# Rescheduling the first normalisation, the attention, node and expert slots against the levels of the edge sort

A Trainium2 kernel in raw Bass, reviewed for correctness before it was run.

## The reference

~~~python
import numpy as np
import jax
import jax.numpy as jnp
def _softmax(x, axis=-1):
    return jax.nn.softmax(x, axis=axis)
def _gelu(x):
    return jax.nn.gelu(x, approximate=True)
def _silu(x):
    return jax.nn.silu(x)
def _sigmoid(x):
    return jax.nn.sigmoid(x)
def _layernorm(x, axis=-1, eps=1e-05):
    m = jnp.mean(x, axis=axis, keepdims=True)
    v = jnp.var(x, axis=axis, keepdims=True)
    return (x - m) / jnp.sqrt(v + eps)
def _scatter_add(tgt, idx, src, axis=0):
    return tgt.at[idx].add(src)
def _segment_sum(src, seg, n):
    return jax.ops.segment_sum(src, seg, n)
kernel_name = 'mk_audio_tower_d1_tok_audfeat256_r4_2c658f'
def setup_inputs(seed: int=0):
    np.random.seed(seed)
    _w = jnp.asarray
    def _rec_inputs():
        import jax
        import jax.numpy as jnp
        _rk = jax.random.key(seed)
        x = -0.000154596 + 0.999967 * jax.random.normal(jax.random.fold_in(_rk, 1), (128, 256, 64), jnp.float32)
        return x
    x = _rec_inputs()
    def _L0_tok_setup():
        import jax, jax.numpy as jnp
        import numpy as np
        N, L, F = (32, 4096, 64)
        POOL = 4
        key = jax.random.key(seed)
        k1, k2 = jax.random.split(key)
        x = jax.random.normal(k1, (N, L, F), dtype=jnp.float32)
        W = jax.random.normal(k2, (F, F), dtype=jnp.float32) * (1.0 / np.sqrt(F))
        return {'x': x, 'W': W, 'pool_size': POOL}
    _L0_tok_all = _L0_tok_setup()
    _L0_tok_in = {k: v for k, v in _L0_tok_all.items() if k in ('W',)}
    del _L0_tok_all
    def _L0_attn_setup():
        import jax, jax.numpy as jnp
        import numpy as np
        F = 64
        key = jax.random.key(seed)
        ks = jax.random.split(key, 6)
        s = 1.0 / np.sqrt(F)
        x = jax.random.normal(ks[0], (16, 256, F), dtype=jnp.float32)
        W_alpha = jax.random.uniform(ks[1], (F, F), minval=-s, maxval=s, dtype=jnp.float32)
        W_beta = jax.random.uniform(ks[2], (F, F), minval=-s, maxval=s, dtype=jnp.float32)
        W_unary = jax.random.uniform(ks[3], (F, F), minval=-s, maxval=s, dtype=jnp.float32)
        b_unary = jax.random.uniform(ks[4], (F,), minval=-s, maxval=s, dtype=jnp.float32)
        W_r = jax.random.uniform(ks[5], (F, F), minval=-s, maxval=s, dtype=jnp.float32)
        return {'x': x, 'W_alpha': W_alpha, 'W_beta': W_beta, 'W_unary': W_unary, 'b_unary': b_unary, 'W_r': W_r}
    _L0_attn_all = _L0_attn_setup()
    _L0_attn_in = {k: v for k, v in _L0_attn_all.items() if k in ('W_alpha', 'W_beta', 'W_unary', 'b_unary', 'W_r')}
    del _L0_attn_all
    def _L0_ffn_setup():
        import jax, jax.numpy as jnp
        import numpy as np
        B, N, D = (16, 1024, 64)
        NUM_EXPERTS, TOP_K, HEADS = (4, 2, 4)
        N_EDGES = 262144
        LN_EPS = 1e-05
        def _layernorm(x, g, b):
            mu = x.mean(-1, keepdims=True)
            var = ((x - mu) ** 2).mean(-1, keepdims=True)
            return (x - mu) * jax.lax.rsqrt(var + LN_EPS) * g + b
        def _forward(x, edge_index, W_gat, att_src, att_dst, b_gat, ln_gamma, ln_beta, W1, b1, W2, b2):
            Bc, Nc, Dc = x.shape
            M = Bc * Nc
            x_flat = x.reshape(M, Dc)
            h = (x_flat @ W_gat).reshape(M, HEADS, NUM_EXPERTS)
            loops = jnp.arange(M, dtype=edge_index.dtype)
            src = jnp.concatenate([edge_index[0], loops])
            dst = jnp.concatenate([edge_index[1], loops])
            a_src = (h * att_src).sum(-1)
            a_dst = (h * att_dst).sum(-1)
            e = jax.nn.leaky_relu(a_src[src] + a_dst[dst], negative_slope=0.2)
            e_max = jax.ops.segment_max(e, dst, num_segments=M)
            ee = jnp.exp(e - e_max[dst])
            denom = jax.ops.segment_sum(ee, dst, num_segments=M)
            alpha = ee / (denom[dst] + 1e-16)
            msg = h[src] * alpha[:, :, None]
            agg = jax.ops.segment_sum(msg, dst, num_segments=M).reshape(M, HEADS * NUM_EXPERTS) + b_gat
            scores = _layernorm(agg, ln_gamma, ln_beta).reshape(M, HEADS, NUM_EXPERTS).mean(1)
            scores = scores.reshape(Bc, Nc, NUM_EXPERTS)
            topk_s, topk_i = jax.lax.top_k(scores, TOP_K)
            w = jax.nn.softmax(topk_s, axis=-1)
            out = jnp.zeros_like(x)
            for ei in range(NUM_EXPERTS):
                g = jnp.where(topk_i == ei, w, 0.0).sum(-1)
                hh = jax.nn.gelu(x @ W1[ei] + b1[ei], approximate=False)
                out = out + g[..., None] * (hh @ W2[ei] + b2[ei])
            return out
        key = jax.random.key(seed)
        ks = jax.random.split(key, 8)
        s = 0.05
        return {'x': jax.random.normal(ks[0], (B, N, D), jnp.float32), 'W_gat': jax.random.normal(ks[1], (D, HEADS * NUM_EXPERTS), jnp.float32) * s, 'att_src': jax.random.normal(ks[2], (HEADS, NUM_EXPERTS), jnp.float32) * s, 'att_dst': jax.random.normal(ks[3], (HEADS, NUM_EXPERTS), jnp.float32) * s, 'b_gat': jnp.zeros((HEADS * NUM_EXPERTS,), jnp.float32), 'ln_gamma': jnp.ones((HEADS * NUM_EXPERTS,), jnp.float32), 'ln_beta': jnp.zeros((HEADS * NUM_EXPERTS,), jnp.float32), 'W1': jax.random.normal(ks[4], (NUM_EXPERTS, D, 2 * D), jnp.float32) * s, 'b1': jnp.zeros((NUM_EXPERTS, 2 * D), jnp.float32), 'W2': jax.random.normal(ks[5], (NUM_EXPERTS, 2 * D, D), jnp.float32) * s, 'b2': jnp.zeros((NUM_EXPERTS, D), jnp.float32), 'edge_index': jax.random.randint(ks[6], (2, N_EDGES), 0, B * N, jnp.int32)}
    _L0_ffn_all = _L0_ffn_setup()
    _L0_ffn_in = {k: v for k, v in _L0_ffn_all.items() if k in ('W_gat', 'att_src', 'att_dst', 'b_gat', 'ln_gamma', 'ln_beta', 'W1', 'b1', 'W2', 'b2', 'edge_index')}
    del _L0_ffn_all
    return {'x': x, 'L0_tok_W': _L0_tok_in['W'], 'L0_attn_W_alpha': _L0_attn_in['W_alpha'], 'L0_attn_W_beta': _L0_attn_in['W_beta'], 'L0_attn_W_unary': _L0_attn_in['W_unary'], 'L0_attn_b_unary': _L0_attn_in['b_unary'], 'L0_attn_W_r': _L0_attn_in['W_r'], 'L0_ffn_W_gat': _L0_ffn_in['W_gat'], 'L0_ffn_att_src': _L0_ffn_in['att_src'], 'L0_ffn_att_dst': _L0_ffn_in['att_dst'], 'L0_ffn_b_gat': _L0_ffn_in['b_gat'], 'L0_ffn_ln_gamma': _L0_ffn_in['ln_gamma'], 'L0_ffn_ln_beta': _L0_ffn_in['ln_beta'], 'L0_ffn_W1': _L0_ffn_in['W1'], 'L0_ffn_b1': _L0_ffn_in['b1'], 'L0_ffn_W2': _L0_ffn_in['W2'], 'L0_ffn_b2': _L0_ffn_in['b2'], 'L0_ffn_edge_index': _L0_ffn_in['edge_index']}
def reference(x, L0_tok_W, L0_attn_W_alpha, L0_attn_W_beta, L0_attn_W_unary, L0_attn_b_unary, L0_attn_W_r, L0_ffn_W_gat, L0_ffn_att_src, L0_ffn_att_dst, L0_ffn_b_gat, L0_ffn_ln_gamma, L0_ffn_ln_beta, L0_ffn_W1, L0_ffn_b1, L0_ffn_W2, L0_ffn_b2, L0_ffn_edge_index):
    import jax
    import jax.numpy as jnp
    def _L0_tok_ref(x, W, pool_size):
        import jax, jax.numpy as jnp
        import numpy as np
        N, L, F = (32, 4096, 64)
        POOL = 4
        n, l, f = x.shape
        lc = l - l % pool_size
        xw = x[:, :lc, :].reshape(n, lc // pool_size, pool_size, f)
        raw = jnp.einsum('nlpf,fg->nlpg', xw, W)
        att = jax.nn.softmax(raw, axis=-2)
        return jnp.sum(xw * att, axis=-2)
    def _L0_attn_ref(x, W_alpha, W_beta, W_unary, b_unary, W_r):
        import jax, jax.numpy as jnp
        import numpy as np
        F = 64
        B, N, _ = x.shape
        alpha = jnp.einsum('bnf,gf->bng', x, W_alpha)
        beta = jnp.einsum('bnf,gf->bng', x, W_beta)
        unary = jnp.einsum('bnf,gf->bng', x, W_unary) + b_unary
        scores = jnp.einsum('bif,bjf->bij', alpha, beta)
        scores = scores * (1.0 - jnp.eye(N, dtype=x.dtype))
        att = jnp.einsum('bij,bjf->bif', scores, unary) / N
        out = jnp.einsum('bif,gf->big', att, W_r) + x
        return out
    def _L0_ffn_ref(x, W_gat, att_src, att_dst, b_gat, ln_gamma, ln_beta, W1, b1, W2, b2, edge_index):
        import jax, jax.numpy as jnp
        import numpy as np
        B, N, D = (16, 1024, 64)
        NUM_EXPERTS, TOP_K, HEADS = (4, 2, 4)
        N_EDGES = 262144
        LN_EPS = 1e-05
        def _layernorm(x, g, b):
            mu = x.mean(-1, keepdims=True)
            var = ((x - mu) ** 2).mean(-1, keepdims=True)
            return (x - mu) * jax.lax.rsqrt(var + LN_EPS) * g + b
        def _forward(x, edge_index, W_gat, att_src, att_dst, b_gat, ln_gamma, ln_beta, W1, b1, W2, b2):
            Bc, Nc, Dc = x.shape
            M = Bc * Nc
            x_flat = x.reshape(M, Dc)
            h = (x_flat @ W_gat).reshape(M, HEADS, NUM_EXPERTS)
            loops = jnp.arange(M, dtype=edge_index.dtype)
            src = jnp.concatenate([edge_index[0], loops])
            dst = jnp.concatenate([edge_index[1], loops])
            a_src = (h * att_src).sum(-1)
            a_dst = (h * att_dst).sum(-1)
            e = jax.nn.leaky_relu(a_src[src] + a_dst[dst], negative_slope=0.2)
            e_max = jax.ops.segment_max(e, dst, num_segments=M)
            ee = jnp.exp(e - e_max[dst])
            denom = jax.ops.segment_sum(ee, dst, num_segments=M)
            alpha = ee / (denom[dst] + 1e-16)
            msg = h[src] * alpha[:, :, None]
            agg = jax.ops.segment_sum(msg, dst, num_segments=M).reshape(M, HEADS * NUM_EXPERTS) + b_gat
            scores = _layernorm(agg, ln_gamma, ln_beta).reshape(M, HEADS, NUM_EXPERTS).mean(1)
            scores = scores.reshape(Bc, Nc, NUM_EXPERTS)
            topk_s, topk_i = jax.lax.top_k(scores, TOP_K)
            w = jax.nn.softmax(topk_s, axis=-1)
            out = jnp.zeros_like(x)
            for ei in range(NUM_EXPERTS):
                g = jnp.where(topk_i == ei, w, 0.0).sum(-1)
                hh = jax.nn.gelu(x @ W1[ei] + b1[ei], approximate=False)
                out = out + g[..., None] * (hh @ W2[ei] + b2[ei])
            return out
        return _forward(x, edge_index, W_gat, att_src, att_dst, b_gat, ln_gamma, ln_beta, W1, b1, W2, b2)
    h = _L0_tok_ref(x, L0_tok_W, 4)
    h = h + _L0_attn_ref(_layernorm(h, axis=-1), L0_attn_W_alpha, L0_attn_W_beta, L0_attn_W_unary, L0_attn_b_unary, L0_attn_W_r)
    h = h + _L0_ffn_ref(_layernorm(h, axis=-1), L0_ffn_W_gat, L0_ffn_att_src, L0_ffn_att_dst, L0_ffn_b_gat, L0_ffn_ln_gamma, L0_ffn_ln_beta, L0_ffn_W1, L0_ffn_b1, L0_ffn_W2, L0_ffn_b2, L0_ffn_edge_index)
    return h
_drawn_inputs = setup_inputs
def setup_inputs(seed=0):
    import zlib
    import numpy as np
    out = dict(_drawn_inputs(seed))
    spreads = {'L0_ffn_b_gat': (0.0, 2.0),
     'L0_ffn_ln_gamma': (1.0, 0.6),
     'L0_ffn_ln_beta': (0.0, 0.8),
     'L0_ffn_b1': (0.0, 0.649),
     'L0_ffn_b2': (0.0, 0.1)}
    factors = {'L0_attn_b_unary': 4.192,
     'L0_ffn_att_src': 64.0,
     'L0_ffn_att_dst': 183.183,
     'L0_ffn_W_gat': 4.577}
    for name, (base, spread) in spreads.items():
        noise = np.random.default_rng([zlib.crc32(name.encode()), seed]).standard_normal(out[name].shape)
        drawn = base * np.exp(spread * noise) if base else spread * noise
        out[name] = jnp.asarray(drawn.astype(out[name].dtype))
    for name, factor in factors.items():
        out[name] = (out[name] * factor).astype(out[name].dtype)
    return out
~~~

## The kernel before

This version passed the check below.

Parts that the change does not touch are left out, as marked.

~~~python
import numpy as np
from contextlib import ExitStack
import concourse.bass as bass
from concourse import mybir
F32 = mybir.dt.float32
I32 = mybir.dt.int32
BF16 = mybir.dt.bfloat16
ALU = mybir.AluOpType
ACT = mybir.ActivationFunctionType
AX = mybir.AxisListType
def audio_tower(nc, x, tok_w, w_alpha, w_beta, w_unary, b_unary, w_r, w_gat, att_src, att_dst,
                b_gat, ln_gamma, ln_beta, w1, b1, w2, b2, edges, out):
    P = 128
    B, L, F = x.shape
    POOL = 4
    SEQ = L // POOL
    M = B * SEQ
    TILES = M // P
    E = edges.shape[1]
    W = E // P
    HALF = W // 2
    NE, _, HID = w1.shape
    HEADS = att_src.shape[0]
    HC = HEADS * NE
    ROW = HC + HEADS
    EXT = HC + 2 * HEADS
    EPS = 1e-5
    BIG = 1e30
    SRC_BITS = M.bit_length() - 1
    NODE = 1 << (2 * SRC_BITS + 2)
    FAR = 1 << (2 * SRC_BITS + 1)
    TILE_BIT = SRC_BITS + P.bit_length() - 1
    LOG_W, LOG_E = W.bit_length() - 1, E.bit_length() - 1
    STEP = 512
    HEADS_N = E // STEP
    C = 32
    HC2 = C // 2
    CHUNK = P * C
    MAX_CHUNKS = E // CHUNK
    PAD = 64
    OUTC = HEADS + HEADS + HC
    SUMS = HEADS + HC
    NS = TILES + 1
    RING = 4
    GA = 4
    GB = 4
    NB = TILES // GB
    GE = 8
    NG = TILES // GE
    sorted_rows = nc.dram_tensor("sorted_rows", (HEADS_N, STEP), F32).ap()
    sorted_padded = nc.dram_tensor("sorted_padded", (PAD + E + CHUNK,), F32).ap()
    table = nc.dram_tensor("table", (M, ROW), F32).ap()
    inject = nc.dram_tensor("inject", (E + M, HEADS), F32).ap()
    results = nc.dram_tensor("results", (E, OUTC), F32).ap()
    with ExitStack() as ctx:
        def sb(name, shape, dt=F32):
            return ctx.enter_context(nc.sbuf_tensor(name, shape, dt))
        def sem(name):
            return ctx.enter_context(nc.semaphore(name))
# ... lines 60 to 188 left out
        HPP = HEADS_N // P
# ... lines 190 to 201 left out
        pt = [ctx.enter_context(nc.psum_tensor(f"pt{i}", [P, 1024], F32)) for i in range(4)]
        names = """weights_in edges_in frames_in0 frames_in1 lane_ready ident_ready mask_ready
            node_ready zeros_ready prep_pe prep_act prep_dve v_chain sorted_ops turned up_done down_done
            hi_ready frames_free frames_t_done frames_t_ready logits_done logits_free shifted pool_exp
            pool_steps pool_max pooled p_chain norm_var norm_sd norm_done x_t_done x_t_ready t_done t_ready
            score_done score_ready score_masked att_done att_ready attn_added ext_x_done
            ext_x_ready ext_done ext_ready hidden_done hidden_ready expert_done expert_ready
# ... lines 209 to 213 left out
        S = {n: sem(n) for n in names}
# ... lines 215 to 227 left out
        block = ctx.enter_context(nc.Block())
        IN_ROW = LOG_W - 1
        IN_ROW_OPS = 4 * IN_ROW * (IN_ROW + 1) // 2
        def level_start(k):
            ops, cur = IN_ROW_OPS, (IN_ROW * (IN_ROW + 1) // 2) % 2
            for j in range(LOG_W, k):
                if j == LOG_W:
                    ops += 2 + 4 * (LOG_W - 1)
                    cur = (cur + 1 + LOG_W) % 2
                else:
                    ops += 4 * (j - LOG_W) + 2 + 12 + 28
                    cur = (cur + j - LOG_W - 1 + 4 + 7) % 2
            return ops, cur
        def level_down(k):
            ops, cur = level_start(k)
            return ops + 4 * (k - LOG_W) + 2 + 12, (cur + k - LOG_W - 1 + 4) % 2
        SORT_OPS, SORT_END = level_start(LOG_E + 1)
        def half(buf, i):
            return sort[buf][:, i * HALF:(i + 1) * HALF]
        def pairs(ap, s):
            return ap.rearrange("p (a t s) -> p a t s", t=2, s=s)
        NORM_LEVEL = LOG_W + 5
        none = range(0)
        ATTENTION = {12: (range(0, 2), range(2, 5)), 13: (range(5, 7), range(7, 10)),
                     14: (range(10, 13), range(13, 16)), 15: (range(16, NB + 3), none)}
        NODES = {16: (range(0, 5), range(5, NG + 1))}
        EXPERT = {17: (range(0, 3), range(3, 5)), 18: (range(5, 8), range(8, 10))}
        N_WEIGHTS = 19 + 3 * NE
        LAST_SLOTS = range(10, NE * NG + 1)
        GATHERS = HC2 * 16
        slots = [S[f"row_in{i}"] for i in range(RING)]
        @block.sync
        def _(sp):
            words = edges.rearrange("t (p w) -> p t w", p=P)
            sp.dma_start(sort[0][:].bitcast(I32), words[:, 1, :]).then_inc(S["edges_in"], 16)
            sp.dma_start(sort[1][:].bitcast(I32), words[:, 0, :]).then_inc(S["edges_in"], 16)
            n_w = 0
            for dst, src in (
                (tok_w2[0:F, 0:F], tok_w), (tok_w2[F:P, F:P], tok_w), (wa[:], w_alpha), (wb[:], w_beta),
                (wu[:, 0:F], w_unary), (wu[:, F:F + 1], b_unary.rearrange("(f a) -> f a", a=1)),
                (wr[:], w_r), (w_ext[:, 0:HC], w_gat),
                (att_col[:, 0:1], att_src.rearrange("h (c a) -> (h c) a", a=1)),
                (att_col[:, 1:2], att_dst.rearrange("h (c a) -> (h c) a", a=1)),
            ):
                if n_w == 0:
                    sp.wait_ge(S["zeros_ready"], 2)
                sp.dma_start(dst, src).then_inc(S["weights_in"], 16)
                n_w += 1
            assert n_w == 10
            sp.dma_start(b2_row[:, 0, :], b2.rearrange("(a e) f -> a (e f)", a=1)).then_inc(S["b2_in"], 16)
            fr = x.rearrange("b (s w) f -> (b s) (w f)", w=POOL).rearrange("(t p) c -> p t c", p=P)
            with sp.Fori(0, TILES // GA // 2) as k:
                for s in range(2):
                    sp.wait_ge(S["frames_free"], 2 * k + s + 1)
                    sp.dma_start(frames[s], fr[:, bass.ds((2 * k + s) * GA, GA), :])\
                      .then_inc(S[f"frames_in{s}"], 16)
            for dst, src in (
# ... lines 285 to 291 left out
            for i in range(3):
                for e in range(NE):
                    sp.dma_start(b2_rows[i:i + 1, e], b2_part[:, i, e].unsqueeze(1).broadcast_to([1, GE, F]))\
                      .then_inc(S["weights_in"], 16)
            flat = inject.rearrange("e h -> (e h)")
# ... lines 297 to 300 left out
            for i in range(16):
                n = E // 16
                sp.dma_start(results[i * n:(i + 1) * n, :].rearrange("(p c) o -> p (c o)", p=P)
                             .rearrange("p (r z) -> p r z", z=512),
                             zeros[:, 0:512].unsqueeze(1).broadcast_to([P, n * OUTC // P // 512, 512]))\
                  .then_inc(S["results_zero"], 16)
            sp.dma_start(sorted_padded[0:PAD].rearrange("(p c) -> p c", p=PAD), zeros[0:PAD, 0:1])\
# ... lines 308 to 313 left out
            sp.dma_start(sorted_padded[PAD:PAD + E].rearrange("(p c) -> p c", p=P), done[:])\
              .then_inc(S["srt_out"], 16)
            sp.wait_ge(S["ext_ready"], NG)
            sp.dma_start(table.rearrange("(t p) c -> p t c", p=P), ext[:, :, 0:ROW]).then_inc(S["table_out"], 16)
            sp.wait_ge(S["table_out"], 16)
# ... lines 319 to 362 left out
        def _(pool):
# ... lines 364 to 379 left out
            CHAIN = ch.n + 3
# ... lines 381 to 391 left out
            A_OPS = 3
            with pool.Fori(0, TILES // GA // 2) as k:
                for s in range(2):
# ... lines 395 to 401 left out
                    ch.link(g.tensor_tensor(fr, fr, lg, ALU.mult))
                    g.tensor_tensor(xn[:, mine, :], tr[:, :, 0], tr[:, :, 1], ALU.add).then_inc(S["pooled"], 1)
                    ch.link(g.tensor_tensor(lg[:, :, 0:2], fr[:, :, 0:2], fr[:, :, 2:4], ALU.add))
                    assert ch.n == A_OPS
                    g.tensor_tensor(h[:, mine, :], lg[:, :, 0], lg[:, :, 1], ALU.add).then_inc(S["pooled"], 1)
                    pool.wait_ge(S["pooled"], 2 * i + 2)
                    pool.sem_inc(S["frames_free"], 1)
            pool.wait_ge(S["norm_done"], 1)
            with pool.Fori(0, NB // 2) as k:
                for r in range(2):
# ... lines 412 to 422 left out
            def fetch(cls):
                for t in range(NS):
                    n = cls * NS + t
                    if n >= RING:
                        pool.wait_ge(S["row_used"], n - RING + 1)
                    g.indirect_dma_start(ring[n % RING], None, sorted_rows,
                                         bass.IndirectOffsetOnAxis(ap=row_i[:, cls, t:t + 1], axis=0))\
                     .then_inc(slots[n % RING], 16)
            pool.wait_ge(S["srt_out"], 32)
            pool.wait_ge(S["row_idx"], 1)
            fetch(0)
            pool.wait_ge(S["zero_out"], 16 * 16)
            pool.wait_ge(S["ext_ready"], NG)
            pool.wait_ge(S["scatter_ready"], 1)
            for t in range(TILES):
                g.indirect_dma_start(inject, bass.IndirectOffsetOnAxis(ap=start_i[:, t:t + 1], axis=0),
                                     ext[:, t, ROW:EXT], None).then_inc(S["scattered"], 16)
            pool.wait_ge(S["table_out"], 16)
            chunks = pool.value_load(chunks_i[0:1, 0:1], min_val=1, max_val=MAX_CHUNKS)
            with pool.Fori(0, chunks) as k:
# ... lines 443 to 445 left out
                ):
                    hold(pool, ready, k + 1)
                    hold(pool, free, 2 * k + 2)
                    for c in range(HC2):
                        g.indirect_dma_start(rows[:, c, :], None, table,
                                             bass.IndirectOffsetOnAxis(ap=idx[:, c:c + 1], axis=0))\
                         .then_inc(S[landed], 16)
            fetch(1)
            hold(pool, "res_out", 16 * chunks + 16)
            for t in range(TILES):
                g.indirect_dma_start(ends[:, t, :], None, results,
                                     bass.IndirectOffsetOnAxis(ap=end_i[:, t:t + 1], axis=0))\
                 .then_inc(S["ends_in"], 16)
        @block.scalar
        def _(act):
            a = nc.scalar
            def copy(dst, src, **kw):
                return a.activation(dst, src, ACT.Copy, **kw)
            act.wait_ge(S["prep_pe"], 1)
            copy(w_score[:], pt[0][0:F, 0:F]).then_inc(S["prep_act"], 1)
            copy(wr_t[:], pt[0][0:F, 128:128 + F]).then_inc(S["prep_act"], 1)
            copy(wg_t[:], pt[0][0:HC, 256:256 + F]).then_inc(S["prep_act"], 1)
            act.wait_ge(S["prep_pe"], 2)
            copy(w_value[:], pt[1][0:F + 1, 0:F], scale=1.0 / SEQ).then_inc(S["prep_act"], 1)
            copy(w_ext[:, HC:EXT], pt[1][0:F, 128:128 + 2 * HEADS]).then_inc(S["prep_act"], 1)
            with act.Fori(0, TILES // GA // 2) as k:
                for s in range(2):
                    i = 2 * k + s
                    act.wait_ge(S["frames_t_done"], i + 1)
                    copy(frames_t[s].rearrange("p a b -> p (a b)"), pt[2 * s][:]).then_inc(S["frames_t_ready"], 1)
                    lg = logits[s].rearrange("p a b c -> p (a b c)")
                    act.wait_ge(S["shifted"], i + 1)
                    a.activation(lg, lg, ACT.Exp).then_inc(S["pool_exp"], 1)
            def root(n):
                act.wait_ge(S["norm_var"], n)
                a.activation(stat[:, 1], stat[:, 1], ACT.Sqrt).then_inc(S["norm_sd"], 1)
            root(1)
            def turned(k):
                ops, cur = level_start(k)
                for i in range(2):
                    act.wait_ge(S["sorted_ops"], ops - 2 * (1 - i))
                    copy(half(1 - cur, i), half(cur, i), scale=turn[:, k - LOG_W:k - LOG_W + 1])\
                        .then_inc(S["turned"], 1)
            turned(LOG_W)
            def attention_slot(j):
                if j < NB:
                    act.wait_ge(S["x_t_done"], j + 1)
                    copy(x_t[j % 3][0:F, :], pt[2][0:F, 0:GB * P]).then_inc(S["x_t_ready"], 1)
                if 0 <= j - 1 < NB:
                    n = j - 1
                    act.wait_ge(S["t_done"], n + 1)
                    copy(t_t[n % 2], pt[2][0:F, 512:512 + GB * P]).then_inc(S["t_ready"], 1)
                    copy(value[n % 3].rearrange("p a b -> p (a b)"), pt[3][:, 512:512 + GB * F])\
                        .then_inc(S["t_ready"], 1)
                if 0 <= j - 2 < NB:
                    n = j - 2
                    act.wait_ge(S["score_done"], n + 1)
                    copy(score[n % 2].rearrange("p a b -> p (a b)"), pt[3][:, 0:GB * P])\
                        .then_inc(S["score_ready"], 1)
                if 0 <= j - 3 < NB:
                    n = j - 3
                    act.wait_ge(S["att_done"], n + 1)
                    if n >= 2:
                        act.wait_ge(S["attn_added"], n - 1)
                    copy(attended[n % 2].rearrange("p a b -> p (a b)"), pt[3][:, 768:768 + GB * F])\
                        .then_inc(S["att_ready"], 1)
            def nodes_slot(j):
                if j < NG:
                    act.wait_ge(S["ext_x_done"], j + 1)
                    copy(xn2_t[:, j * GE * P:(j + 1) * GE * P], pt[2][0:F, :]).then_inc(S["ext_x_ready"], 1)
                if j >= 1:
                    act.wait_ge(S["ext_done"], j)
                    copy(ext[:, (j - 1) * GE:j * GE, :],
                         pt[3][:, 512:512 + GE * EXT].rearrange("p (t c) -> p t c", c=EXT))\
                        .then_inc(S["ext_ready"], 1)
            def expert_slot(j):
                if j < NE * NG:
                    e = j % NE
                    act.wait_ge(S["hidden_done"], j + 1)
                    a.activation(hidden[j % 2], pt[2][:], ACT.Gelu, bias=b1_s[:, e:e + 1])\
                     .then_inc(S["hidden_ready"], 1)
                if j >= 1:
                    g, e = divmod(j - 1, NE)
                    act.wait_ge(S["expert_done"], j)
                    copy(experts[:, g * GE:(g + 1) * GE, e, :],
                         pt[3][:, 0:GE * F].rearrange("p (t f) -> p t f", f=F)).then_inc(S["expert_ready"], 1)
            def beside(k, part):
                for j in ATTENTION.get(k, (none, none))[part]:
                    attention_slot(j)
                for j in NODES.get(k, (none, none))[part]:
                    nodes_slot(j)
                for j in EXPERT.get(k, (none, none))[part]:
                    expert_slot(j)
            for k in range(LOG_W + 1, LOG_E + 1):
                if k == NORM_LEVEL:
                    root(2)
                    act.wait_ge(S["norm_done"], 2)
                    act.wait_ge(S["weights_in"], 16 * N_WEIGHTS)
                turned(k)
                cur = level_start(k)[1]
                d = 2 ** (k - LOG_W - 1)
                n = k - LOG_W - 1
                for i in range(2):
                    act.wait_ge(S["up_done"], 2 * n + i + 1)
                    copy(pairs(half(1 - cur, i), d)[:, :, 1], pairs(pt[i][:], d)[:, :, 1])\
                        .then_inc(S["hi_ready"], 1)
                beside(k, 0)
                cur = level_down(k)[1]
                for i in range(2):
                    act.wait_ge(S["down_done"], 2 * n + i + 1)
                    copy(pairs(half(cur, i), P // 2)[:, :, 1], pairs(pt[i][:], P // 2)[:, :, 1])\
                        .then_inc(S["hi_ready"], 1)
                beside(k, 1)
            for j in LAST_SLOTS:
                expert_slot(j)
            act.wait_ge(S["scatter_ready"], 1)
# ... lines 562 to 586 left out
        def _(pe):
# ... lines 588 to 599 left out
            with pe.Fori(0, TILES // GA // 2) as k:
                for s in range(2):
# ... lines 602 to 612 left out
                    ins.then_inc(S["logits_done"], 1)
            def attention_slot(j):
                if j < NB:
                    if j >= 1:
# ... lines 617 to 620 left out
                if 0 <= j - 1 < NB:
# ... lines 622 to 632 left out
                    ins.then_inc(S["t_done"], 1)
                if 0 <= j - 2 < NB:
                    n = j - 2
                    pe.wait_ge(S["t_ready"], 2 * n + 2)
# ... lines 637 to 642 left out
                    ins.then_inc(S["score_done"], 1)
                if 0 <= j - 3 < NB:
                    n = j - 3
                    pe.wait_ge(S["score_masked"], n + 1)
                    pe.wait_ge(S["t_ready"], 2 * min(j, NB))
                    for i in range(GB):
                        ins = t.matmul(pt[3][:, 768 + i * F:768 + (i + 1) * F], score[n % 2][:, i, :],
                                       value[n % 3][:, i, :], start=True, stop=True)
                    ins.then_inc(S["att_done"], 1)
            def nodes_slot(j):
                if j < NG:
                    if j >= 1:
                        pe.wait_ge(S["ext_x_ready"], j)
                    for i in range(GE):
                        ins = t.transpose(pt[2][0:F, i * P:(i + 1) * P], xn[:, j * GE + i, :], ident[:])
                    ins.then_inc(S["ext_x_done"], 1)
                if j >= 1:
# ... lines 660 to 667 left out
            def expert_slot(j):
                if j == 0:
                    pe.wait_ge(S["ext_x_ready"], NG)
                else:
                    pe.wait_ge(S["hidden_ready"], j)
                if j < NE * NG:
                    g, e = divmod(j, NE)
                    for i in range(2):
                        first = g * GE * P + i * 512
                        ins = t.matmul(pt[2][:, i * 512:(i + 1) * 512], w1_s[:, e, :], xn2_t[:, first:first + 512],
                                       start=True, stop=True)
                    ins.then_inc(S["hidden_done"], 1)
                if j >= 1:
                    e = (j - 1) % NE
                    if j >= 2:
                        pe.wait_ge(S["expert_ready"], j - 1)
                    t.matmul(pt[3][:, 0:GE * F], ones_row[:], b2_rows[:, e].rearrange("p a b -> p (a b)"),
                             start=True, stop=False)
                    for i in range(GE):
                        ins = t.matmul(pt[3][:, i * F:(i + 1) * F], hidden[(j - 1) % 2][:, i * P:(i + 1) * P],
                                       w2_s[:, e, :], start=False, stop=(i == GE - 1))
                    ins.then_inc(S["expert_done"], 1)
            def beside(k, part):
                for j in ATTENTION.get(k, (none, none))[part]:
                    attention_slot(j)
                for j in NODES.get(k, (none, none))[part]:
                    nodes_slot(j)
                for j in EXPERT.get(k, (none, none))[part]:
                    expert_slot(j)
            for k in range(LOG_W + 1, LOG_E + 1):
                if k == NORM_LEVEL:
                    pe.wait_ge(S["norm_done"], 2)
                    pe.wait_ge(S["weights_in"], 16 * N_WEIGHTS)
                cur = level_start(k)[1]
                for i in range(2):
                    pe.wait_ge(S["turned"], 2 * (k - LOG_W) + i + 1)
                    for b in range(HALF // P):
                        ins = t.transpose(pt[i][:, b * P:(b + 1) * P], half(1 - cur, i)[:, b * P:(b + 1) * P],
                                          ident[:])
                    ins.then_inc(S["up_done"], 1)
                beside(k, 0)
                ops, cur = level_down(k)
                for i in range(2):
                    pe.wait_ge(S["sorted_ops"], ops - 2 * (1 - i))
                    for b in range(HALF // P):
                        ins = t.transpose(pt[i][:, b * P:(b + 1) * P], half(cur, i)[:, b * P:(b + 1) * P],
                                          ident[:])
                    ins.then_inc(S["down_done"], 1)
                beside(k, 1)
            pe.wait_ge(S["heads_split"], 1)
            under = pt[0][:, 0:2 * NS]
# ... lines 719 to 721 left out
            ins.then_inc(S["heads_counted"], 1)
            for j in LAST_SLOTS:
                expert_slot(j)
            pe.wait_ge(S["expert_ready"], NE * NG)
            pe.wait_ge(S["scatter_ready"], 1)
            chunks = pe.value_load(chunks_i[0:1, 0:1], min_val=1, max_val=MAX_CHUNKS)
# ... lines 728 to 736 left out
        def _(dve):
# ... lines 738 to 740 left out
            dve.wait_ge(S["lane_ready"], 1)
            for m in range(LOG_E - LOG_W + 1):
                last = v.tensor_scalar(lane_bit[:, m:m + 1], lane[:], m, 1, ALU.logical_shift_right,
                                       ALU.bitwise_and)
# ... lines 745 to 752 left out
            dst_w, src_w = sort[0][:].bitcast(I32), sort[1][:].bitcast(I32)
            far_w = xn[:].rearrange("p t f -> p (t f)").bitcast(I32)[:, 0:W]
            link(v.tensor_scalar(far_w, src_w, float(M - 1), float(FAR), ALU.is_ge, ALU.mult))
            mark(v.tensor_scalar(dst_w, dst_w, SRC_BITS, NODE, ALU.logical_shift_left, ALU.bitwise_or))
# ... lines 757 to 760 left out
            dve.wait_ge(S["mask_ready"], 2)
            v.tensor_scalar(att_sel[:, 0], head_mask[:], att_col[:, 0:1], None, ALU.mult)
            v.tensor_scalar(att_sel[:, 1], head_mask[:], att_col[:, 1:2], None, ALU.mult).then_inc(S["prep_dve"], 1)
            dve.wait_ge(S["b2_in"], 16)
            b2_of = [b2_part[:, i].rearrange("a e f -> a (e f)") for i in range(3)]
            for i in range(2):
                link(v.tensor_copy(b2_of[i], b2_row[:, i]))
                link(v.tensor_tensor(b2_row[:, i + 1], b2_row[:, i], b2_of[i], ALU.subtract))
            v.tensor_copy(b2_of[2], b2_row[:, 2]).then_inc(S["b2_split"], 1)
            dve.wait_ge(S["node_ready"], 3)
# ... lines 771 to 775 left out
            def compare(halves, lo, hi, lesser, greater):
# ... lines 777 to 780 left out
                for i in halves:
                    ended[i] = ops
            def one_half(i, src, dst, d, hi=None):
                if ended[i]:
                    dve.wait_ge(S["sorted_ops"], ended[i])
                a, b = pairs(src, d), pairs(dst, d)
                compare((i,), a[:, :, 0], a[:, :, 1] if hi is None else pairs(hi, d)[:, :, 1],
                        b[:, :, 0], b[:, :, 1])
            def both_halves(cur, d):
                for i in range(2):
                    one_half(i, half(cur, i), half(1 - cur, i), d)
                return 1 - cur
            def across_halves(cur):
                dve.wait_ge(S["sorted_ops"], max(ended))
                compare((0, 1), half(cur, 0), half(cur, 1), half(1 - cur, 0), half(1 - cur, 1))
                return 1 - cur
            def shift_logits(i):
                s = i % 2
                lg = pt[2 * s + 1][:].rearrange("p (t w f) -> p t w f", w=POOL, f=F)
                most = tree[s][:, :, 2]
                dve.wait_ge(S["logits_done"], i + 1)
                if i >= 2:
                    dve.wait_ge(S["pooled"], 2 * (i - 1))
                v.tensor_reduce(most, lg.rearrange("p t w f -> p t f w"), AX.X, ALU.max).then_inc(S["pool_max"], 1)
                dve.wait_ge(S["pool_max"], i + 1)
                v.tensor_tensor(logits[s], lg, most.unsqueeze(2).broadcast_to([P, GA, POOL, F]), ALU.subtract)\
                 .then_inc(S["shifted"], 1)
                dve.wait_ge(S["shifted"], i + 1)
                dve.sem_inc(S["logits_free"], 1)
            dve.sem_inc(S["frames_free"], 2)
            dve.sem_inc(S["logits_free"], 2)
            cur, stages = 0, 0
            for k in range(1, LOG_W):
                for j in range(k - 1, -1, -1):
                    if ops:
                        dve.wait_ge(S["sorted_ops"], ops)
                    a, b = (sort[s][:].rearrange("p (u r a t s) -> p u r a t s", r=2, a=2 ** (k - j - 1), t=2,
                                                 s=2 ** j) for s in (cur, 1 - cur))
                    for r in range(2):
                        compare((0, 1), a[:, :, r, :, 0], a[:, :, r, :, 1], b[:, :, r, :, r], b[:, :, r, :, 1 - r])
                    cur = 1 - cur
                    stages += 1
                    if stages % 3 == 0 and stages // 3 <= TILES // GA:
                        shift_logits(stages // 3 - 1)
            def normalise(n):
                mean, sd = stat[:, 0], stat[:, 1]
                def over(ap):
                    return ap.unsqueeze(2).broadcast_to([P, TILES, F])
                link(v.tensor_reduce(mean, h[:], AX.X, ALU.add))
                link(v.tensor_scalar(mean, mean, 1.0 / F, None, ALU.mult))
                link(v.tensor_tensor(xn[:], h[:], over(mean), ALU.subtract))
                link(v.tensor_tensor(square, xn[:], xn[:], ALU.mult))
                link(v.tensor_reduce(sd, square, AX.X, ALU.add))
                v.tensor_scalar(sd, sd, 1.0 / F, EPS, ALU.mult, ALU.add).then_inc(S["norm_var"], 1)
                dve.wait_ge(S["norm_sd"], n)
                link(v.reciprocal(sd, sd))
                v.tensor_tensor(xn[:], xn[:], over(sd), ALU.mult).then_inc(S["norm_done"], 1)
            dve.wait_ge(S["pooled"], 2 * (TILES // GA))
            link(v.reciprocal(xn[:], xn[:]))
            link(v.tensor_tensor(h[:], h[:], xn[:], ALU.mult))
            normalise(1)
            cur = 1 - cur
            dve.wait_ge(S["turned"], 2)
            cur = across_halves(cur)
            for j in range(LOG_W - 2, -1, -1):
                cur = both_halves(cur, 2 ** j)
            assert (ops, cur) == level_start(LOG_W + 1)
            for k in range(LOG_W + 1, LOG_E + 1):
                if k == NORM_LEVEL:
                    dve.wait_ge(S["attn_added"], NB)
                    normalise(2)
                n = k - LOG_W - 1
                for i in range(2):
                    dve.wait_ge(S["hi_ready"], 4 * n + i + 1)
                    one_half(i, pt[i][:], half(cur, i), 2 ** n, hi=half(1 - cur, i))
                for m in range(n - 1, -1, -1):
                    cur = both_halves(cur, 2 ** m)
                cur = across_halves(cur)
                for d in (4 * P, 2 * P, P):
                    cur = both_halves(cur, d)
                assert (ops, cur) == level_down(k)
                for i in range(2):
# ... lines 863 to 869 left out
            dve.wait_ge(S["sorted_ops"], SORT_OPS)
            mark(v.tensor_scalar(head_tile_i[:], heads, TILE_BIT, None, ALU.logical_shift_right))
            link(v.tensor_scalar(head_lane_i[:], heads, SRC_BITS, P - 1, ALU.logical_shift_right, ALU.bitwise_and))
            mark(v.tensor_copy(head_tile[:], head_tile_i[:]))
            link(v.tensor_copy(head_lane[:], head_lane_i[:]))
            tiles_flat = tile_row[:].rearrange("p a b -> p (a b)")
            for c in range(HPP):
                mark(v.tensor_scalar(lane_over[:, c, :], lane_row[:], head_lane[:, c:c + 1], None, ALU.is_gt))
                mark(v.tensor_scalar(tile_same[:, c, :], tiles_flat, head_tile[:, c:c + 1], None, ALU.is_equal))
                mark(v.tensor_scalar(tile_over[:, c, :], tiles_flat, head_tile[:, c:c + 1], None, ALU.is_gt))
            dve.wait_ge(S["v_chain"], c1.n)
            dve.sem_inc(S["heads_split"], 1)
            link(v.tensor_scalar(goal[:, 0], node_i[:], SRC_BITS, NODE, ALU.logical_shift_left, ALU.bitwise_or))
            link(v.tensor_scalar(goal[:, 1], goal[:, 0], FAR, None, ALU.bitwise_or))
            goal_f = goal[:].bitcast(F32)
            dve.wait_ge(S["heads_counted"], 1)
            under = pt[0][:, 0:2 * NS].rearrange("p (a b) -> p a b", a=2)
            link(v.tensor_scalar(row_f[:], under, 1.0, 0.0, ALU.subtract, ALU.max))
            v.tensor_copy(row_i[:], row_f[:]).then_inc(S["row_idx"], 1)
            def words_under(cls):
# ... lines 890 to 898 left out
            def counts(cls):
                dve.wait_ge(S["shift_in"], 48 * (cls + 1))
                link(v.tensor_tensor(count[:, cls], nxt[:, cls], lower[:, cls, 0:TILES], ALU.subtract))
                link(v.tensor_scalar(has[:, cls], count[:, cls], 0.0, None, ALU.is_gt))
            words_under(0)
# ... lines 904 to 933 left out
            EDGE_OPS = 89
            with dve.Fori(0, chunks) as k:
# ... lines 936 to 944 left out
                SUM, TOP = (ALU.mult, ALU.add), (ALU.add, ALU.max)
# ... lines 946 to 954 left out
                ch.link(v.tensor_copy(tails[:, 0, 0:HEADS], a_d[:, :, C - 1]))
                v.tensor_copy(tails[:, 1, 0:HEADS], lasts[:].broadcast_to([P, HEADS])).then_inc(S["tail_ready"], 1)
                carried(0, HEADS, state_d, SUM, carry_d[:])
                for i in range(HEADS):
# ... lines 959 to 977 left out
                ch.link(v.tensor_scalar(lasts[:], lasts[:], 1.0, BIG, ALU.subtract, ALU.mult))
                v.tensor_copy(tails[:, 1, 0:HEADS], lasts[:].broadcast_to([P, HEADS])).then_inc(S["tail_ready"], 1)
                carried(1, HEADS, state_m, TOP, carry_m[:])
                ch.mark(v.tensor_copy(top[:, :, 0], carry_m[:]))
# ... lines 982 to 984 left out
                ch.link(v.tensor_tensor(keep, top[:, :, 0:C], top[:, :, 1:], ALU.subtract))
                v.tensor_scalar(keep, keep, 0.0, None, ALU.min).then_inc(S["exp_go"], 1)
                v.tensor_tensor(wgt[:, 0:HEADS], logit, top[:, :, 1:], ALU.subtract).then_inc(S["exp_go"], 1)
                ch.link(v.tensor_tensor(passing[:], carry_m[:], top[:, :, C], ALU.subtract))
                v.scalar_tensor_tensor(passing[:], passing[:], 0.0, lasts[:].broadcast_to([P, HEADS]), ALU.min,
# ... lines 990 to 1006 left out
                v.tensor_copy(tails[:, 1, HEADS:].rearrange("p (a b) -> p a b", b=NE),
                              passing[:].unsqueeze(2).broadcast_to([P, HEADS, NE])).then_inc(S["tail_ready"], 1)
                carried(2, SUMS, state_s, SUM, carry_s[:])
                dve.wait_ge(S["res_out"], 16 * (k + 1))
# ... lines 1011 to 1020 left out
            link, mark = cf.link, cf.mark
            def by_head(ap):
                return ap.unsqueeze(2).broadcast_to([P, TILES, HEADS])
            def last_row(lo, hi):
# ... lines 1025 to 1036 left out
            v.tensor_tensor(mg, mg, mtop.unsqueeze(1).broadcast_to([P, 3, TILES, HEADS]),
                            ALU.subtract).then_inc(S["mg_go"], 1)
            dve.wait_ge(S["mg_exp"], 1)
            link(v.tensor_tensor(mg[:, 2], mg[:, 2], by_head(count[:, 1]), ALU.mult))
            total = mtop
            mark(v.tensor_tensor(total, ends[:, :, HEADS:2 * HEADS], mg[:, 0], ALU.mult))
            agg = ends[:, :, 2 * HEADS:]
            def heads4(ap):
                return ap.rearrange("p t (h c) -> p t h c", c=NE)
            def wide(ap):
                return ap.unsqueeze(3).broadcast_to([P, TILES, HEADS, NE])
            tmp = xn[:, :, 0:HC]
# ... lines 1049 to 1067 left out
            dve.wait_ge(S["f_chain"], cf.n)
            def per_row(ap):
                return ap[:].unsqueeze(1).broadcast_to([P, TILES, HC])
            def per_token(ap, n=HC):
                return ap.unsqueeze(2).broadcast_to([P, TILES, n])
            dve.wait_ge(S["weights_in"], 16 * N_WEIGHTS)
# ... lines 1074 to 1079 left out
            link(v.tensor_reduce(sd, tmp, AX.X, ALU.add))
            v.tensor_scalar(sd, sd, 1.0 / HC, EPS, ALU.mult, ALU.add).then_inc(S["var_go"], 1)
            dve.wait_ge(S["sd_ready"], 1)
            link(v.reciprocal(sd, sd))
# ... lines 1084 to 1095 left out
            link(v.tensor_reduce(mean, sc, AX.X, ALU.max))
            v.tensor_tensor(sc, sc, per_token(mean, NE), ALU.subtract).then_inc(S["gate_go"], 1)
            link(v.tensor_scalar(cmp, cmp, 1.5, None, ALU.is_lt))
            dve.wait_ge(S["gate_exp"], 1)
# ... lines 1100 to 1102 left out
            link(v.tensor_tensor(gate, gate, per_token(mean, NE), ALU.mult))
            dve.wait_ge(S["expert_ready"], NE * NG)
            q = TILES // 4
            for i in range(4):
# ... lines 1107 to 1115 left out
_INS = ["x", "L0_tok_W", "L0_attn_W_alpha", "L0_attn_W_beta", "L0_attn_W_unary", "L0_attn_b_unary",
# ... lines 1117 to 1119 left out
def kernel(**inputs):
# ... lines 1121 to 1124 left out
    for name in _INS:
        a = np.ascontiguousarray(inputs[name])
        arrays[f"in_{name}"] = a
        args.append(nc.dram_tensor(f"in_{name}", a.shape, mybir.dt.from_np(a.dtype), kind="ExternalInput").ap())
    b, l, f = inputs["x"].shape
    args.append(nc.dram_tensor("out_0", (b, l // 4, f), F32, kind="ExternalOutput").ap())
# ... lines 1131 to 1134 left out
~~~

## The change

The edge sort keeps the Vector engine busy for a long time, and the dense layers are placed beside it on TensorE and ScalarE. The change feeds the pooling every second stage instead of every third, and runs the first normalisation at in-row stage 36. All 19 attention slots then run in one sequence that begins during the remaining in-row stages; on ScalarE `turned(LOG_W)`, which waits for the end of those stages, stands before slot 12. The second normalisation moves to level `LOG_W + 2`, the node slots to level 13, and the expert slots spread over levels 14 to 18, so that few of them remain after the sort.

~~~diff
--- before.py
+++ after.py
@@ -245,14 +245,17 @@
         def half(buf, i):
             return sort[buf][:, i * HALF:(i + 1) * HALF]
         def pairs(ap, s):
             return ap.rearrange("p (a t s) -> p a t s", t=2, s=s)
-        NORM_LEVEL = LOG_W + 5
+        NORM_STAGE = 36
+        NORM_LEVEL = LOG_W + 2
+        TURN_SLOT = 12
         none = range(0)
-        ATTENTION = {12: (range(0, 2), range(2, 5)), 13: (range(5, 7), range(7, 10)),
-                     14: (range(10, 13), range(13, 16)), 15: (range(16, NB + 3), none)}
-        NODES = {16: (range(0, 5), range(5, NG + 1))}
-        EXPERT = {17: (range(0, 3), range(3, 5)), 18: (range(5, 8), range(8, 10))}
+        NODES = {13: (range(0, 5), range(5, NG + 1))}
+        EXPERT = {14: (range(0, 3), range(3, 5)), 15: (range(5, 8), range(8, 11)),
+                  16: (range(11, 14), range(14, 17)), 17: (range(17, 20), range(20, 23)),
+                  18: (range(23, 26), range(26, 28))}
+        LAST_SLOTS = range(28, NE * NG + 1)
         N_WEIGHTS = 19 + 3 * NE
         LAST_SLOTS = range(10, NE * NG + 1)
         GATHERS = HC2 * 16
         slots = [S[f"row_in{i}"] for i in range(RING)]
@@ -485,9 +488,8 @@
                 for i in range(2):
                     act.wait_ge(S["sorted_ops"], ops - 2 * (1 - i))
                     copy(half(1 - cur, i), half(cur, i), scale=turn[:, k - LOG_W:k - LOG_W + 1])\
                         .then_inc(S["turned"], 1)
-            turned(LOG_W)
             def attention_slot(j):
                 if j < NB:
                     act.wait_ge(S["x_t_done"], j + 1)
                     copy(x_t[j % 3][0:F, :], pt[2][0:F, 0:GB * P]).then_inc(S["x_t_ready"], 1)
@@ -529,14 +531,17 @@
                     act.wait_ge(S["expert_done"], j)
                     copy(experts[:, g * GE:(g + 1) * GE, e, :],
                          pt[3][:, 0:GE * F].rearrange("p (t f) -> p t f", f=F)).then_inc(S["expert_ready"], 1)
             def beside(k, part):
-                for j in ATTENTION.get(k, (none, none))[part]:
-                    attention_slot(j)
                 for j in NODES.get(k, (none, none))[part]:
                     nodes_slot(j)
                 for j in EXPERT.get(k, (none, none))[part]:
                     expert_slot(j)
+            act.wait_ge(S["norm_done"], 1)
+            for j in range(NB + 3):
+                if j == TURN_SLOT:
+                    turned(LOG_W)
+                attention_slot(j)
             for k in range(LOG_W + 1, LOG_E + 1):
                 if k == NORM_LEVEL:
                     root(2)
                     act.wait_ge(S["norm_done"], 2)
@@ -687,14 +692,15 @@
                         ins = t.matmul(pt[3][:, i * F:(i + 1) * F], hidden[(j - 1) % 2][:, i * P:(i + 1) * P],
                                        w2_s[:, e, :], start=False, stop=(i == GE - 1))
                     ins.then_inc(S["expert_done"], 1)
             def beside(k, part):
-                for j in ATTENTION.get(k, (none, none))[part]:
-                    attention_slot(j)
                 for j in NODES.get(k, (none, none))[part]:
                     nodes_slot(j)
                 for j in EXPERT.get(k, (none, none))[part]:
                     expert_slot(j)
+            pe.wait_ge(S["norm_done"], 1)
+            for j in range(NB + 3):
+                attention_slot(j)
             for k in range(LOG_W + 1, LOG_E + 1):
                 if k == NORM_LEVEL:
                     pe.wait_ge(S["norm_done"], 2)
                     pe.wait_ge(S["weights_in"], 16 * N_WEIGHTS)
@@ -806,8 +812,21 @@
                 v.tensor_tensor(logits[s], lg, most.unsqueeze(2).broadcast_to([P, GA, POOL, F]), ALU.subtract)\
                  .then_inc(S["shifted"], 1)
                 dve.wait_ge(S["shifted"], i + 1)
                 dve.sem_inc(S["logits_free"], 1)
+            def normalise(n):
+                mean, sd = stat[:, 0], stat[:, 1]
+                def over(ap):
+                    return ap.unsqueeze(2).broadcast_to([P, TILES, F])
+                link(v.tensor_reduce(mean, h[:], AX.X, ALU.add))
+                link(v.tensor_scalar(mean, mean, 1.0 / F, None, ALU.mult))
+                link(v.tensor_tensor(xn[:], h[:], over(mean), ALU.subtract))
+                link(v.tensor_tensor(square, xn[:], xn[:], ALU.mult))
+                link(v.tensor_reduce(sd, square, AX.X, ALU.add))
+                v.tensor_scalar(sd, sd, 1.0 / F, EPS, ALU.mult, ALU.add).then_inc(S["norm_var"], 1)
+                dve.wait_ge(S["norm_sd"], n)
+                link(v.reciprocal(sd, sd))
+                v.tensor_tensor(xn[:], xn[:], over(sd), ALU.mult).then_inc(S["norm_done"], 1)
             dve.sem_inc(S["frames_free"], 2)
             dve.sem_inc(S["logits_free"], 2)
             cur, stages = 0, 0
             for k in range(1, LOG_W):
@@ -819,27 +838,15 @@
                     for r in range(2):
                         compare((0, 1), a[:, :, r, :, 0], a[:, :, r, :, 1], b[:, :, r, :, r], b[:, :, r, :, 1 - r])
                     cur = 1 - cur
                     stages += 1
-                    if stages % 3 == 0 and stages // 3 <= TILES // GA:
-                        shift_logits(stages // 3 - 1)
-            def normalise(n):
-                mean, sd = stat[:, 0], stat[:, 1]
-                def over(ap):
-                    return ap.unsqueeze(2).broadcast_to([P, TILES, F])
-                link(v.tensor_reduce(mean, h[:], AX.X, ALU.add))
-                link(v.tensor_scalar(mean, mean, 1.0 / F, None, ALU.mult))
-                link(v.tensor_tensor(xn[:], h[:], over(mean), ALU.subtract))
-                link(v.tensor_tensor(square, xn[:], xn[:], ALU.mult))
-                link(v.tensor_reduce(sd, square, AX.X, ALU.add))
-                v.tensor_scalar(sd, sd, 1.0 / F, EPS, ALU.mult, ALU.add).then_inc(S["norm_var"], 1)
-                dve.wait_ge(S["norm_sd"], n)
-                link(v.reciprocal(sd, sd))
-                v.tensor_tensor(xn[:], xn[:], over(sd), ALU.mult).then_inc(S["norm_done"], 1)
-            dve.wait_ge(S["pooled"], 2 * (TILES // GA))
-            link(v.reciprocal(xn[:], xn[:]))
-            link(v.tensor_tensor(h[:], h[:], xn[:], ALU.mult))
-            normalise(1)
+                    if stages % 2 == 0 and stages // 2 <= TILES // GA:
+                        shift_logits(stages // 2 - 1)
+                    if stages == NORM_STAGE:
+                        dve.wait_ge(S["pooled"], 2 * (TILES // GA))
+                        link(v.reciprocal(xn[:], xn[:]))
+                        link(v.tensor_tensor(h[:], h[:], xn[:], ALU.mult))
+                        normalise(1)
             cur = 1 - cur
             dve.wait_ge(S["turned"], 2)
             cur = across_halves(cur)
             for j in range(LOG_W - 2, -1, -1):
~~~

## The check

The check is the build for the chip, then a run in the instruction-level simulator with its race detector on. The run must end, and the outputs must be finite and agree with the reference within bounds. The ways it can end:

A. it passes
B. a data race: two accesses to the same memory (SBUF, PSUM or DRAM) that nothing orders, a PSUM bank conflict among them
C. a semaphore race: a wait that different increments can meet, or an increment or clear that is not ordered with a wait and can change what the wait sees
D. deadlock or hang: instructions wait on each other for ever, whether the build finds the cycle, the simulator stops, or the run times out
E. NaN or inf turns up in an output or on the way
F. wrong values: finite, but they differ from the reference by more than the check allows
G. a read of memory that was never written or still holds another tile's data, or an access out of bounds
H. the build refuses the kernel: no space, an operand or instruction that the hardware rules do not allow, or a check of the builder such as low-precision accumulation
I. the chip stops the program with an error

## The review, before the run

Sizes: M = 8192, TILES = 64, NB = 16, NG = 8, NE·NG = 32, LOG_W = 11, LOG_E = 18.

**Expert slots (least trust).** The new `EXPERT` table covers slots 0 to 27, and the change adds `LAST_SLOTS = range(28, NE * NG + 1)`. Two lines below, the old `LAST_SLOTS = range(10, NE * NG + 1)` still stands and is the one that binds. Both engines therefore run slots 0..27 beside the sort and then slots 10..32, so 10..27 run twice.

The waits are absolute counts, so the second visit is not held back.
- After the first pass `hidden_done` = `hidden_ready` = 28 and `expert_done` = `expert_ready` = 27.
- On ScalarE, slots 10..27 wait for `hidden_done` ≥ 11..28 and `expert_done` ≥ 10..27. All are already met, so it runs through 18 slots. It recomputes `hidden` from a stale `pt[2]` and overwrites `experts` entries 9..26 from a stale `pt[3]`.
- On TensorE, after `heads_counted`, slot 10 waits only `hidden_ready` ≥ 10 and `expert_ready` ≥ 9, both long past. It writes `pt[2]`, `pt[3]` and reads `hidden[1]`. Slot 11 follows and overwrites `pt[2]` with no wait on a ScalarE read.

ScalarE, waiting at slot 28 for `hidden_done` ≥ 29, is released by TensorE's repeated slot 10. It starts the Gelu over all of `pt[2]` while TensorE goes on to write `pt[2]` for slot 11. Nothing orders these two accesses, which share banks and quadrants. `pt[3]` and `hidden[0..1]` are unordered in the same way.

The final waits also lose their meaning. `expert_ready` reaches 27 + 23 = 50, so the count of `dve.wait_ge(S["expert_ready"], NE * NG)` is reached at the repeated slot 14, with ScalarE still writing `experts`, though DVE itself comes to this wait only after `gate_exp`, which ScalarE raises behind all its expert slots. TensorE's own wait for 32 before the chunk loop is early. No count falls short (`hidden_done` reaches 28 + 22 = 50), so this does not hang. If the race went unreported, the output would be wrong.

**Attention run back to back.**
- Start: both engines wait `norm_done` ≥ 1, which DVE gives after `pooled` = 32. Pooling no longer holds any `pt`.
- `x_t[j % 3]`: the previous reader is the score of slot j-1; ScalarE waited its `score_done` there. Safe.
- `value[n % 3]`, `score[n % 2]`, `t_t[n % 2]`: the earlier reader's `att_done` or `score_done` is waited one slot before the rewrite. Safe.
- `attended[n % 2]`: the `attn_added` wait remains.
- The `pt[3]` handshakes are unchanged; the old table already ran up to three slots in succession.

**Deadlock around `TURN_SLOT`.** DVE waits `turned` ≥ 2, which ScalarE gives at slot 12. Slots 0..11 need TensorE and Pool, and nothing shown there needs DVE after `norm_done` 1. Level 12 needs ScalarE past slot 18, also reachable. No cycle found.

**First normalisation at stage 36.** Pooling shifts fall at stages 2..32, all 16 of them, before 36. The loop has 55 stages, so it is reached once. `normalise` is now defined before its use. Its chain semaphore is separate from `sorted_ops`, and the asserts on `(ops, cur)` still hold. ScalarE calls `root(1)` before its attention slots.

**Second normalisation at level 13.** DVE waits `attn_added` ≥ 16. ScalarE and TensorE wait `norm_done` ≥ 2 and the weights before the node slots. Expert slot 0 at level 14 waits `ext_x_ready` ≥ 8. Counts agree.

**Build, shapes, numerics.** No new operand, tile or dtype. Rebinding `LAST_SLOTS` is legal Python, and the ranges stay inside the buffers. The arithmetic is unchanged apart from the repeated slots.

The PSUM page of the Trainium skill says that a TensorE write and another engine's access to one bank and quadrant at the same time collide. The repeated slots allow exactly that.

Chances: A 2%, B 83%, C 4%, D 2%, E 1%, F 6%, G 1%, H 1%, I 0%.
Forecast: B.

## The result

The version failed with a data race.

~~~text
RaceCondition: Single-core race (core 0)
WRITE(hidden) without proper synchronization with prior op WRITE(hidden) which is Activation instruction #233, but this WRITE is only synchronized with Activation instructions through #232.
Prior Instruction I-1842 : ACT Activation wait:S[hidden_done]>=28 out=[dt.float32@hidden_set:[[1024, 128], [1, 1024]]] in=[dt.float32@pt2_set:[[1024, 128], [1, 1024]], dt.float32@b1_s_set+3:[[4, 128], [1, 1]], 1, 0] func=ActivationFunctionType.Gelu  update:S[hidden_ready]++1
Current Instruction I-1850 : ACT Activation wait:S[hidden_done]>=12 out=[dt.float32@hidden_set:[[1024, 128], [1, 1024]]] in=[dt.float32@pt2_set:[[1024, 128], [1, 1024]], dt.float32@b1_s_set+3:[[4, 128], [1, 1]], 1, 0] func=ActivationFunctionType.Gelu  update:S[hidden_ready]++1
  Fi
~~~

## The repair

A later version passed the same check. Against the failing version:

~~~diff
--- before.py
+++ after.py
@@ -250,19 +250,18 @@
         NORM_LEVEL = LOG_W + 2
         TURN_SLOT = 12
         none = range(0)
         NODES = {13: (range(0, 5), range(5, NG + 1))}
         EXPERT = {14: (range(0, 3), range(3, 5)), 15: (range(5, 8), range(8, 11)),
                   16: (range(11, 14), range(14, 17)), 17: (range(17, 20), range(20, 23)),
                   18: (range(23, 26), range(26, 28))}
         LAST_SLOTS = range(28, NE * NG + 1)
         N_WEIGHTS = 19 + 3 * NE
-        LAST_SLOTS = range(10, NE * NG + 1)
         GATHERS = HC2 * 16
         slots = [S[f"row_in{i}"] for i in range(RING)]
         @block.sync
         def _(sp):
             words = edges.rearrange("t (p w) -> p t w", p=P)
             sp.dma_start(sort[0][:].bitcast(I32), words[:, 1, :]).then_inc(S["edges_in"], 16)
             sp.dma_start(sort[1][:].bitcast(I32), words[:, 0, :]).then_inc(S["edges_in"], 16)
             n_w = 0
             for dst, src in (
~~~

## Why

**The fault.** The change adds a new boundary for the tail of the expert slots, but the old one still stands two lines below it:

`LAST_SLOTS = range(28, NE * NG + 1)`
`N_WEIGHTS = 19 + 3 * NE`
`LAST_SLOTS = range(10, NE * NG + 1)`

The last assignment binds. The new `EXPERT` table already runs slots 0 to 27 beside levels 14 to 18. `for j in LAST_SLOTS: expert_slot(j)` then starts again at 10, on ScalarE and on TensorE. Slots 10 to 27 are issued twice.

**The two instructions.** In `expert_slot`, ScalarE waits `hidden_done` for `j + 1` and writes `hidden[j % 2]` with bias column `j % NE`.
- The prior instruction waits `S[hidden_done]>=28`, so j = 27. It is the last slot of `18: (range(23, 26), range(26, 28))`.
- The current one waits `S[hidden_done]>=12`, so j = 11. It comes later in ScalarE's program, so it is the repeat.
- Both j are odd, so both write `hidden[1]`. Both have j % 4 = 3, which fits `b1_s_set+3` in both lines.

**Why nothing orders them.** In a single pass, each Gelu is ordered behind the one two slots earlier through TensorE. TensorE's slot j waits `hidden_ready` ≥ j before it raises `hidden_done` to j + 1. Within that single pass, the first proof that slot 27's Gelu has finished would therefore be `hidden_done` ≥ 29.

The highest waits ScalarE has met by then are these:
- `hidden_done` ≥ 28. TensorE raised it after `hidden_ready` ≥ 27, which covers the Gelus up to slot 26.
- `expert_done` ≥ 27. TensorE raised it after `expert_ready` ≥ 26, which covers the copy of slot 26.

That copy stands directly before slot 27's Gelu in ScalarE's code. This fits "only synchronized with Activation instructions through #232" against #233.

The repeated slots 10 and 11 wait for `hidden_done` ≥ 11 and 12 and `expert_done` ≥ 10 and 11. These old values were met long before and prove nothing new. The repeated slot 10 passes the checker because it writes `hidden[0]`, whose last write (slot 26) and last read (TensorE's slot 27) are covered. The repeated slot 11 is the first unordered write.

**The repair.** It deletes the one line `LAST_SLOTS = range(10, NE * NG + 1)`. The tail then runs slots 28 to 32 once. Slot 28 waits `hidden_done` ≥ 29, and slot 29, the next writer of `hidden[1]`, waits ≥ 30. This cures the fault: every slot runs once and each count again names one event. It does not merely quiet the report.

The repair keeps the rest of the change: stage 36 for the first normalisation, the attention slots in one run, `TURN_SLOT`, level 13 for the nodes and the `EXPERT` table. That version passed, so none of these caused the failure on its own.

**Not settled.** The run stopped at the first report. Later conflicts on `pt[2]`, `pt[3]` and `experts`, the early release of `dve.wait_ge(S["expert_ready"], NE * NG)`, and whether the final values would have been wrong are not run.

## On a chip

The reported pair is two writes by one engine whose queue is strict FIFO according to the skill's TensorE page, and nothing shown says that this pair alone would do harm on a chip. By the code, the repeated slots also let TensorE write `pt[2]` while ScalarE may be reading it. The Trainium skill's PSUM page says such an overlap raises a collision error and gives wrong reads; this was not run.

## The review in hindsight

The forecast was right, and so was its cause. The deciding step was reading past the added line: "the old `LAST_SLOTS = range(10, NE * NG + 1)` still stands and is the one that binds". It then set the absolute waits of slots 10..27 against the counts already reached.

One flaw is real, though small. The review placed the race between ScalarE and TensorE, on `pt[2]` at ScalarE's slot 28 and TensorE's repeated slot 11, and called `hidden[0..1]` unordered "in the same way". The tool stopped earlier, on ScalarE against itself.

The review had already written that ScalarE "recomputes `hidden`" with all waits met, but treated this as stale data. It did not ask what orders the repeated Gelu behind slot 27's Gelu on the same engine. Following `hidden_ready` to `hidden_done` for slot 27 would have shown that in a single pass `hidden_done` ≥ 29 is the first proof of it, and that the repeated slot 11 waits for 12.

## What to carry to other kernels

When a change moves a schedule table, check that every slot is issued exactly once on each engine, and look below each new constant for an older assignment of the same name. Where a count is not reset, waits on its absolute values are already met on a second visit to a slot and order nothing new. In raw semaphore code, ask of each buffer rewrite which wait proves that the previous write has finished, even when the same engine made both.
